# A change to a kernel

A Trainium2 kernel in Tile for eight cores. Each change is traced through the code before it is run; then its result is given, and at the end why.

## The inputs

From the reference program:

~~~python
kernel_name = 'mk_macaron_d1_jaxref_r8_90a7e0'
_drawn_inputs = setup_float32
def setup_float32(seed: int=0):
    np.random.seed(seed)
    _w = jnp.asarray
    def _L0_attn_setup():
        import jax, jax.numpy as jnp
        import numpy as np
        N_HEAD = 16
        EPS = 1e-05
        ROPE_BASE = 10000.0
        key = jax.random.key(0)
        ks = jax.random.split(key, 6)
        B, T, C = (2, 256, 128)
        s = 0.02
        return {'x': jax.random.normal(ks[0], (B, T, C), dtype=jnp.float32), 'wq': jax.random.normal(ks[1], (C, C), dtype=jnp.float32) * s, 'wk': jax.random.normal(ks[2], (C, C), dtype=jnp.float32) * s, 'wv': jax.random.normal(ks[3], (C, C), dtype=jnp.float32) * s, 'wproj': jax.random.normal(ks[4], (C, C), dtype=jnp.float32) * s, 'g_rms': jnp.ones((C // N_HEAD,), dtype=jnp.float32)}
    _L0_attn_in = _L0_attn_setup()
    def _L0_ffn_setup():
        import jax, jax.numpy as jnp
        import numpy as np
        D_MODEL, D_FF, N_EXP = (128, 512, 8)
        key = jax.random.key(0)
        ks = jax.random.split(key, 8)
        s = lambda fan_in: 1.0 / np.sqrt(fan_in)
        x = jax.random.normal(ks[0], (4, 256, D_MODEL), dtype=jnp.float32)
        Wr = jax.random.uniform(ks[1], (N_EXP, D_MODEL), jnp.float32, -s(D_MODEL), s(D_MODEL))
        br = jax.random.uniform(ks[2], (N_EXP,), jnp.float32, -s(D_MODEL), s(D_MODEL))
        W1 = jax.random.uniform(ks[3], (N_EXP, D_FF, D_MODEL), jnp.float32, -s(D_MODEL), s(D_MODEL))
        b1 = jax.random.uniform(ks[4], (N_EXP, D_FF), jnp.float32, -s(D_MODEL), s(D_MODEL))
        W2 = jax.random.uniform(ks[5], (N_EXP, D_MODEL, D_FF), jnp.float32, -s(D_FF), s(D_FF))
        b2 = jax.random.uniform(ks[6], (N_EXP, D_MODEL), jnp.float32, -s(D_FF), s(D_FF))
        return {'x': x, 'Wr': Wr, 'br': br, 'W1': W1, 'b1': b1, 'W2': W2, 'b2': b2}
    _L0_ffn_in = _L0_ffn_setup()
    _d = {'L0_attn_x': _L0_attn_in['x'], 'L0_attn_wq': _L0_attn_in['wq'], 'L0_attn_wk': _L0_attn_in['wk'], 'L0_attn_wv': _L0_attn_in['wv'], 'L0_attn_wproj': _L0_attn_in['wproj'], 'L0_attn_g_rms': _L0_attn_in['g_rms'], 'L0_ffn_Wr': _L0_ffn_in['Wr'], 'L0_ffn_br': _L0_ffn_in['br'], 'L0_ffn_W1': _L0_ffn_in['W1'], 'L0_ffn_b1': _L0_ffn_in['b1'], 'L0_ffn_W2': _L0_ffn_in['W2'], 'L0_ffn_b2': _L0_ffn_in['b2']}
    _x0 = _d['L0_attn_x']
    _d['L0_attn_x'] = jax.random.normal(jax.random.fold_in(jax.random.key(0), 1), (16, 256, 128), dtype=_x0.dtype)
    del _x0
    return _d
def setup_float32(seed=0):
    import zlib
    import numpy as np
    out = dict(_drawn_inputs(seed))
    spreads = {'L0_attn_g_rms': (1.0, 0.6)}
    factors = {'L0_attn_wq': 6.196, 'L0_attn_wk': 8.0, 'L0_attn_wv': 5.443, 'L0_attn_wproj': 5.307}
    for name, (base, spread) in spreads.items():
        noise = np.random.default_rng([zlib.crc32(name.encode()), seed]).standard_normal(out[name].shape)
        drawn = base * np.exp(spread * noise) if base else spread * noise
        out[name] = jnp.asarray(drawn.astype(out[name].dtype))
    for name, factor in factors.items():
        out[name] = (out[name] * factor).astype(out[name].dtype)
    return out
def setup_inputs():
    return {k: jnp.asarray(v).astype(jnp.bfloat16) for k, v in setup_float32(0).items()}
~~~

## The kernel

This version passes the check below.

~~~python
import numpy as np
import ml_dtypes
import concourse.bass as bass
from concourse import mybir
F32 = mybir.dt.float32
BF16 = mybir.dt.bfloat16
F16 = mybir.dt.float16
OP = mybir.AluOpType
AF = mybir.ActivationFunctionType
AX = mybir.AxisListType
EPS = 1e-5
C1, C2 = 80, 96
G2MAX = 27.0
SH = 0.25
RSQ8 = float(1.0 / np.sqrt(8.0))
def input_shard_spec():
    m = ("core_a", "core_b", "hbm")
    return {"L0_attn_x": (m, None, None), "L0_ffn_W1": (m, None, None), "L0_ffn_W2": (m, None, None),
            "L0_ffn_b1": (m, None)}
def _tables():
    p = np.arange(128)
    inv = (1.0 / 10000.0 ** (np.arange(0, 8, 2, dtype=np.float32) / np.float32(8))).astype(np.float32)
    pos = (2 * p[:, None] + np.arange(2)[None, :]).astype(np.float32)
    fr = (pos[:, :, None] * inv).astype(np.float32)
    cos, sin = np.cos(fr), np.sin(fr)
    ct = np.concatenate([cos, cos], -1).reshape(128, 16)
    st = np.concatenate([sin, -sin], -1).reshape(128, 16)
    row0 = np.zeros((128, 128)); row0[0] = 1
    ce = np.zeros((128, 64)); ce[0, 0:32] = np.tile(C1 * np.arange(8), 4); ce[0, 32:64] = np.tile(C2 * np.arange(8), 4)
    cbf = np.concatenate([np.eye(128), p[:, None] < p[None, :], np.ones((128, 128)), row0, ce, ct, st], 1)
    hm = np.stack([((p // 8) % 4 == i) for i in range(4)], 1)
    return np.concatenate([cbf, hm], 1).astype(ml_dtypes.bfloat16)
def kernel(tc, ins, outs):
    nc = tc.nc
    cbf_np = _tables()
    NB = cbf_np.shape[1]
    cbf_d = nc.inline_tensor(cbf_np, name="cbf")
    V, S, P, T, G = nc.vector, nc.scalar, nc.sync, nc.tensor, nc.gpsimd
    GRP = [list(range(8))]
    with tc.tile_pool(name="sb", bufs=1) as sb, tc.tile_pool(name="wk", bufs=1) as wk, \
            tc.tile_pool(name="ps", bufs=1, space=bass.MemoryType.PSUM) as psp:
        uid = [0]
        def pst(b, dt=F32, nb=1):
            uid[0] += 1
            return psp.tile([128, nb * (512 if dt == F32 else 1024)], dt, name="pb%d_%d" % (b, uid[0]), offset=b * 2048)
        def copy(eng, out, in_):
            (S.copy if eng is S else eng.tensor_copy)(out, in_)
        x_in = ins["L0_attn_x"]
        xb = sb.tile([128, 4, 128], BF16, name="xb")
        cb = sb.tile([128, NB], BF16, name="cb")
        slotc = sb.tile([128, 16], F32, name="slotc")
        hm = sb.tile([128, 4], F32, name="hm")
        ident32 = sb.tile([128, 128], F32, name="ident32")
        iota = sb.tile([128, 8 * C2], F16, name="iota")
        wr = sb.tile([8, 128], BF16, name="wr")
        brb = sb.tile([128, 8], BF16, name="brb")
        gb = sb.tile([128, 8], BF16, name="gb")
        w1 = sb.tile([128, 4, 128], BF16, name="w1")
        w2 = sb.tile([128, 512], BF16, name="w2")
        b1c = sb.tile([128, 4], BF16, name="b1c")
        b2b = sb.tile([128, 1024], BF16, name="b2b")
        wqkv = sb.tile([128, 4, 128], BF16, name="wqkv")
        S.preload_act_table_set("natural_log_exp_and_others")
        P.dma_start(out=w1[:], in_=ins["L0_ffn_W1"][0, :, :].rearrange("(p c) d -> p c d", c=4))
        P.dma_start(out=b1c[:], in_=ins["L0_ffn_b1"][0, :].rearrange("(p c) -> p c", c=4))
        P.dma_start(out=cb[:], in_=cbf_d[:, :])
        P.dma_start(out=xb[:].rearrange("p (s j) d -> p s (j d)", s=2), in_=x_in[:, :, :].rearrange("s (p j) d -> p s (j d)", j=2))
        P.dma_start(out=wr[:], in_=ins["L0_ffn_Wr"][:, :])
        P.dma_start(out=w2[:], in_=ins["L0_ffn_W2"][0, :, :])
        P.dma_start(out=brb[:], in_=ins["L0_ffn_br"][:].partition_broadcast(128))
        P.dma_start(out=b2b[0:C2, :], in_=ins["L0_ffn_b2"][:, :].rearrange("e f -> (e f)").partition_broadcast(C2))
        for k, nm in enumerate(("wq", "wk", "wv", "wproj")):
            P.dma_start(out=wqkv[:, k, :], in_=ins["L0_attn_" + nm][:, :])
        P.dma_start(out=gb[:], in_=ins["L0_attn_g_rms"][:].partition_broadcast(128))
        ident, tri, ones, row0 = cb[:, 0:128], cb[:, 128:256], cb[:, 256:384], cb[:, 384:512]
        ce, ct, st = cb[:, 512:576], cb[:, 576:592], cb[:, 592:608]
        for k, c in enumerate((C1, C2)):
            G.iota(slotc[:, 8 * k:8 * k + 8], [[c, 8]], base=0, channel_multiplier=1, allow_small_or_imprecise_dtypes=True)
        G.iota(iota[:], [[1, 8 * C2]], base=0, channel_multiplier=0, allow_small_or_imprecise_dtypes=True)
        epst = sb.tile([128, 1], F32, name="epst")
        V.memset(epst[:], EPS)
        mhalf = sb.tile([128, 1], F32, name="mhalf")
        V.memset(mhalf[:], -0.5)
        I32 = mybir.dt.int32
        cnt = sb.tile([128, 4, 8], F32, name="cnt")
        cap = sb.tile([128, 4, 8], F32, name="cap")
        bad = sb.tile([128, 44], F32, name="bad")
        bsum = sb.tile([128, 4], F32, name="bsum")
        badm = sb.tile([16, 1], F32, name="badm")
        bade = sb.tile([16, 8, 1], F32, name="bade")
        badi = sb.tile([16, 1], I32, name="badi")
        G.memset(cap[:, 0:2, :], float(C1))
        G.memset(cap[:, 2:4, :], float(C2))
        def check_g():
            G.tensor_tensor(bad[:, 36:44], gb[:], gb[:], OP.mult)
            G.tensor_scalar(bad[:, 36:44], bad[:, 36:44], G2MAX, None, OP.is_gt)
        def check_routes():
            V.tensor_tensor(bad[:, 0:32], cnt[:].rearrange("p r e -> p (r e)"), cap[:].rearrange("p r e -> p (r e)"), OP.is_gt)
            V.tensor_reduce(bsum[:], cnt[:], AX.X, OP.add)
            V.tensor_scalar(bad[:, 32:36], bsum[:], 256.0, None, OP.not_equal)
            V.tensor_reduce(badm[:], bad[0:16, :], AX.X, OP.max)
        vaug = [sb.tile([128, 2, 16, 9], BF16, name="vaug%d" % s) for s in range(2)]
        for s in range(2):
            G.memset(vaug[s][:], 1.0)
        G.tensor_copy(hm[:], cb[:, 608:612])
        G.tensor_copy(ident32[:], ident)
        wrT = sb.tile([128, 8], F32, name="wrT")
        wrTb = sb.tile([128, 8], BF16, name="wrTb")
        wrc = sb.tile([128, 8], F32, name="wrc")
        wrhi = sb.tile([128, 8], BF16, name="wrhi")
        wrlo = sb.tile([128, 8], BF16, name="wrlo")
        def prep_router():
            t = pst(2, BF16)
            T.transpose(t[:, 0:8], wr[:], ident[0:8, 0:8])
            S.copy(wrTb[:], t[:, 0:8])
            S.copy(wrT[:], t[:, 0:8])
            yield
            t = pst(6)
            T.matmul(t[:, 0:8], ones, wrTb[:], start=True, stop=True)
            yield
            V.scalar_tensor_tensor(wrc[:], t[:, 0:8], -1.0 / 128, wrT[:], OP.mult, OP.add)
            yield
            V.tensor_copy(wrhi[:], wrc[:])
            yield
            V.tensor_tensor(wrlo[:], wrc[:], wrhi[:], OP.subtract)
            yield
        w1T = sb.tile([128, 8, 512], BF16, name="w1T")
        w2T = sb.tile([128, 8, 512], BF16, name="w2T")
        w1m = sb.tile([128, 512], BF16, name="w1m")
        w2m = sb.tile([128, 512], BF16, name="w2m")
        w1f = sb.tile([128, 4, 128], BF16, name="w1f")
        rs = sb.tile([128, 4], F32, name="rs")
        ident2 = sb.tile([128, 128], BF16, name="ident2")
        b1k = sb.tile([128, 4], F32, name="b1k")
        junk = sb.tile([128, 128], BF16, name="junk")
        def prep_w1a():
            V.tensor_reduce(rs[:, 0:2], w1[:, 0:2, :], AX.X, OP.add)
            V.tensor_scalar(b1k[:], b1c[:], 1.0 / (128 * SH), None, OP.mult)
            for c in (2, 3):
                S.activation(junk[:], w1[:, c, :], AF.Copy, scale=-1.0 / 128, accum_out=rs[:, c:c + 1])
            V.scalar_tensor_tensor(rs[:, 0:2], rs[:, 0:2], -1.0 / 128, b1k[:, 0:2], OP.mult, OP.add)
            V.tensor_tensor(rs[:, 2:4], rs[:, 2:4], b1k[:, 2:4], OP.add)
            for c in range(4):
                if c < 2:
                    V.tensor_scalar(w1f[:, c, :], w1[:, c, :], rs[:, c:c + 1], None, OP.add)
                else:
                    S.activation(w1f[:, c, :], w1[:, c, :], AF.Identity, bias=rs[:, c:c + 1])
        def prep_w2():
            t = pst(7, BF16)
            w2v = w2[:].rearrange("d (p c) -> d c p", c=4)
            for c in range(4):
                T.transpose(t[:, c * 128:(c + 1) * 128], w2v[:, c, :], ident)
            S.copy(w2m[:], t[:, 0:512])
        def prep_w1b():
            t = [pst(3, BF16), pst(4, BF16)]
            for c in range(4):
                T.transpose(t[c // 2][:, (c % 2) * 128:(c % 2 + 1) * 128], w1f[:, c, :], ident)
            V.tensor_copy(w1m[:, 0:256], t[0][:, 0:256])
            S.copy(w1m[:, 256:512], t[1][:, 0:256])
        def send_w():
            with tc.collective(replica_groups=GRP, shared_outs=[w1T[:], w2T[:]], sems=2) as cc:
                sa, sb_ = cc.sems
                cc.remote_dma_broadcast_einops(w1T[:], w1m[:], remote_sem=sa, repeat="R p f -> S p R f")
                cc.remote_dma_broadcast_einops(w2T[:], w2m[:], remote_sem=sb_, repeat="R p f -> S p R f")
                cc.wait_inc(sa, 16, acquire=[w1T[:]])
                cc.wait_inc(sb_, 16, acquire=[w2T[:]])
        wT = sb.tile([128, 4, 128], BF16, name="wT")
        wall = sb.tile([128, 640], BF16, name="wall")
        gct = sb.tile([128, 2, 8], BF16, name="gct")
        gst = sb.tile([128, 2, 8], BF16, name="gst")
        gsw = sb.tile([128, 8], BF16, name="gsw")
        wphi = sb.tile([128, 8], BF16, name="wphi")
        wplo = sb.tile([128, 8], BF16, name="wplo")
        def prep_attn():
            t = pst(3, BF16)
            for k in range(4):
                T.transpose(t[:, k * 128:(k + 1) * 128], wqkv[:, k, :], ident)
            V.tensor_copy(wT[:].rearrange("p k d -> p (k d)"), t[:, 0:512])
            yield
            t = pst(0)
            wv = wT[:].rearrange("p k d -> p (k d)")
            T.matmul(t[:, 0:384], ones, wv[:, 0:384], start=True, stop=True)
            T.matmul(t[:, 384:392], wqkv[:, 3, :], wrhi[:], start=True, stop=False)
            T.matmul(t[:, 384:392], wqkv[:, 3, :], wrlo[:], start=False, stop=True)
            V.scalar_tensor_tensor(wall[:, 0:256], t[:, 0:256], -1.0 / 128, wv[:, 0:256], OP.mult, OP.add)
            V.scalar_tensor_tensor(wall[:, 512:640], t[:, 256:384], -1.0 / 128, wv[:, 256:384], OP.mult, OP.add)
            V.tensor_copy(wphi[:], t[:, 384:392])
            V.tensor_tensor(wplo[:], t[:, 384:392], wphi[:], OP.subtract)
            wv_ = wall[:, 0:256].rearrange("p (h a b) -> p h a b", a=2, b=4)
            ws_ = wall[:, 256:512].rearrange("p (h a b) -> p h a b", a=2, b=4)
            for a in range(2):
                G.tensor_copy(ws_[:, :, a, :], wv_[:, :, 1 - a, :])
            check_g()
            G.tensor_copy(gsw[:, 0:4], gb[:, 4:8])
            G.tensor_copy(gsw[:, 4:8], gb[:, 0:4])
            G.tensor_tensor(gct[:], ct.rearrange("p (j k) -> p j k", j=2), gb[:].unsqueeze(1).to_broadcast([128, 2, 8]), OP.mult)
            G.tensor_tensor(gst[:], st.rearrange("p (j k) -> p j k", j=2), gsw[:].unsqueeze(1).to_broadcast([128, 2, 8]), OP.mult)
            yield
        def warm(n):
            d = pst(4)
            for _ in range(n):
                T.matmul(d[:], ident, cb[:, 0:512], start=True, stop=True)
        def wt(s, shape, dt, name, bufs=1):
            return wk.tile(shape, dt, name=name + str(s), tag=name + str(s), bufs=bufs)
        def bnstats(s, X, n):
            mv = wt(s, [128, n, 2], F32, "mv")
            st6 = wt(s, [128, n, 6], F32, "st6")
            for i in range(n):
                V.bn_stats(st6[:, i, :], X[:, i, :])
            for i in range(n):
                V.bn_aggr(mv[:, i, :], st6[:, i, :])
            return mv
        def route(seqs, X, first, bk, out, C, f, xeng=None, dge=None, dbe=S, xpe=V, pool=False):
            s0, n = seqs[0], 2 * len(seqs)
            lnv = wt(s0, [128, n], F32, "lnv")
            rstd = wt(s0, [128, n], F32, "rstd")
            std = wt(s0, [128, n], F32, "std")
            mv = wt(s0, [128, n, 2], F32, "mv")
            st6 = wt(s0, [128, n, 6], F32, "st6")
            for i in range(n):
                V.bn_stats(st6[:, i, :], X[:, i, :])
                if first:
                    yield
            for i in range(n):
                V.bn_aggr(mv[:, i, :], st6[:, i, :])
            def rsd():
                S.activation(lnv[:], mv[:, :, 1], AF.Ln, bias=epst[:])
                S.activation(std[:], lnv[:], AF.Exp, scale=0.5)
                S.activation(rstd[:], lnv[:], AF.Exp, scale=-0.5)
            bias = wt(s0, [128, n, 8], F32, "lbias")
            if first:
                XT = wt(s0, [128, n * 128], BF16, "XT16")
                t = pst(bk[0], BF16)
                t2 = pst(bk[1], BF16)
                for i in range(n):
                    T.transpose((t if i < 2 else t2)[:, (i % 2) * 128:(i % 2 + 1) * 128], X[:, i, :], ident)
                S.copy(XT[:, 0:256], t[:, 0:256])
                V.tensor_copy(XT[:, 256:512], t2[:, 0:256])
                yield
                rsd()
                yield
                lgp = pst(bk[2])
                for i in range(n):
                    xt_i = XT[:, i * 128:(i + 1) * 128]
                    T.matmul(lgp[:, i * 8:i * 8 + 8], xt_i, wrhi[:], start=True, stop=False)
                    T.matmul(lgp[:, i * 8:i * 8 + 8], xt_i, wrlo[:], start=False, stop=True)
                V.tensor_tensor(bias[:], std[:].unsqueeze(2).to_broadcast([128, n, 8]), brb[:].unsqueeze(1).to_broadcast([128, n, 8]), OP.mult)
            else:
                yield
                lgp = lgy[s0]
                if pool:
                    ve = rsqrt_pool(s0, mv[:, :, 1], rstd[:])
                    yield
                    V.tensor_tensor(std[:], ve[:], rstd[:], OP.mult)
                else:
                    rsd()
                for i in range(n):
                    V.scalar_tensor_tensor(bias[:, i, :], brb[:], std[:, i:i + 1], lgx[s0][:, i, :], OP.mult, OP.add)
            nsh = wt(s0, [128, n], F32, "nsh")
            xh = wt(s0, [128, n, 128], BF16, "xh")
            lg = wt(s0, [128, n, 8], F32, "lg")
            V.tensor_tensor(lg[:], lgp[:, 0:8 * n].rearrange("p (i e) -> p i e", e=8), bias[:], OP.add)
            mx = wt(s0, [128, n], F32, "mx")
            V.tensor_reduce(mx[:], lg[:], AX.X, OP.max)
            oh = wt(s0, [128, n, 8], BF16, "oh")
            V.tensor_tensor(oh[:], lg[:], mx[:].unsqueeze(2).to_broadcast([128, n, 8]), OP.is_equal)
            V.scalar_tensor_tensor(nsh[:], std[:], -SH, mv[:, :, 0], OP.mult, OP.add)
            if first:
                V.scalar_tensor_tensor(nsh[:], nsh[:], -1.0, rstd[:], OP.mult, OP.mult)
                for i in range(n):
                    S.activation(xh[:, i, :], X[:, i, :], AF.Identity, bias=nsh[:, i:i + 1], scale=rstd[:, i:i + 1])
            else:
                for i in range(n):
                    xeng.tensor_scalar(xh[:, i, :], X[:, i, :], nsh[:, i:i + 1], rstd[:, i:i + 1], OP.subtract, OP.mult)
            yield
            rk = pst(bk[1] if first else bk[2])
            r = rk[:, 0:8 * n]
            T.matmul(r, row0, ce[:, 32 * f:32 * f + 8 * n], start=True, stop=False, skip_group_check=True)
            T.matmul(r, tri, oh[:].rearrange("p i e -> p (i e)"), start=False, stop=False, skip_group_check=True)
            for k in range(n // 2):
                T.matmul(rk[:, 16 * k + 8:16 * k + 16], ones, oh[:, 2 * k, :], start=False, stop=True, skip_group_check=True)
            for k in range(n // 2):
                for i in range(2):
                    T.matmul(lgp[:, 64 + 8 * k:72 + 8 * k], ones, oh[:, 2 * k + i, :], start=(i == 0), stop=(i == 1), skip_group_check=True)
            dm = wt(s0, [128, n, 8], F32, "dm")
            V.tensor_tensor(dm[:], r.rearrange("p (i e) -> p i e", e=8), oh[:], OP.mult)
            dest = wt(s0, [128, n], F32, "dest")
            V.tensor_reduce(dest[:], dm[:], AX.X, OP.add)
            V.tensor_copy(cnt[:, 2 * f + s0:2 * f + s0 + n // 2, :], lgp[:, 64:64 + 4 * n].rearrange("p (k e) -> p k e", e=8))
            yield
            Pm, dg = {}, {}
            for k, s in enumerate(seqs):
                Pm[s] = wt(s, [128, 2, 8 * C2], BF16, "Pm")[:, :, 0:8 * C]
                for i in range(2):
                    V.tensor_scalar(Pm[s][:, i, :], iota[:, 0:8 * C], dest[:, 2 * k + i:2 * k + i + 1], None, OP.is_equal)
                out[s] = (wt(s, [128, 8 * C2], BF16, "xps"), wt(s, [128, 256], F16, "db"))
                if not first:
                    yield
                    dg[s] = dest_diag(s, dest[:, 2 * k:2 * k + 2], dge)
            if first:
                for k, s in enumerate(seqs):
                    dg[s] = dest_diag(s, dest[:, 2 * k:2 * k + 2], V if k == 0 else G)
            yield
            for k, s in enumerate(seqs):
                xp = [pst(bk[3 * k])[:, 0:4 * C], pst(bk[3 * k + 1])[:, 0:4 * C]]
                def gather(h, i):
                    T.matmul(xp[h], xh[:, 2 * k + i, :], Pm[s][:, i, h * 4 * C:(h + 1) * 4 * C], start=(i == 0), stop=(i == 1))
                dbp = pst(bk[3 * k + 2])
                def columns():
                    T.matmul(dbp[:, 0:256], ones, dg[s][:].rearrange("p i t -> p (i t)"), start=True, stop=True)
                if first:
                    for i in range(2):
                        for h in range(2):
                            gather(h, i)
                    columns()
                    copy(S, out[s][0][:, 0:4 * C], xp[0])
                    copy(xpe if k == 0 else S, out[s][0][:, 4 * C:8 * C], xp[1])
                    copy(dbe if k == 0 else V, out[s][1][:], dbp[:, 0:256])
                else:
                    gather(0, 0)
                    gather(0, 1)
                    copy(S, out[s][0][:, 0:4 * C], xp[0])
                    yield
                    gather(1, 0)
                    gather(1, 1)
                    copy(xpe, out[s][0][:, 4 * C:8 * C], xp[1])
                    yield
                    columns()
                    copy(dbe, out[s][1][:], dbp[:, 0:256])
                yield
        def dest_diag(s, d2, eng):
            dg = wt(s, [128, 2, 128], F16, "dg")
            for i in range(2):
                eng.tensor_scalar(dg[:, i, :], ident, d2[:, i:i + 1], None, OP.mult)
            return dg
        def unperm(s, db, C, f, gset=(3, 7), per=3):
            pt_ = wt(s, [C2, 8, 256], BF16, "PT")
            PT[s] = pt_
            order = [e for e in range(8) if e in gset] + [e for e in range(8) if e not in gset]
            for n, e in enumerate(order):
                (G if e in gset else V).tensor_scalar(pt_[0:C, e, :], db[0:C, :], slotc[0:C, 8 * f + e:8 * f + e + 1], None, OP.is_equal)
                if n >= len(gset) and (n - len(gset)) % per == per - 1:
                    yield
            yield
        rt, qk, yv, PT, xb1, lgx, lgy = {}, {}, {}, {}, {}, {}, {}
        class Experts:
            def __init__(self, s, xps, hb, yb, ub, C, X=None):
                self.s, self.xps, self.hb, self.yb, self.C, self.X = s, xps, hb, yb, C, X
                self.un, self.hT, self.ysb, self.n = pst(ub), {}, {}, 0
                self.out = self.un[:, 0:256]
            def H(self, es, eng):
                C = self.C
                for e in es:
                    hp = pst(self.hb[e % len(self.hb)])
                    for c in range(4):
                        T.matmul(hp[:, c * C:(c + 1) * C], w1T[:, e, c * 128:(c + 1) * 128], self.xps[:, e * C:(e + 1) * C], start=True, stop=True)
                    hT = wt(self.s, [128, 4 * C2], BF16, "hT", 8)[:, 0:4 * C]
                    if eng is S:
                        S.activation(hT, hp[:, 0:4 * C], AF.Relu)
                    else:
                        V.tensor_scalar(hT, hp[:, 0:4 * C], 0.0, None, OP.max)
                    self.hT[e] = hT
            def Y(self, ep, eng):
                C = self.C
                yp = pst(self.yb[ep % len(self.yb)])
                bias = eng is S
                if bias:
                    T.matmul(yp[0:C, 0:256], row0[0:C2, 0:C], b2b[0:C2, ep * 256:(ep + 1) * 256], start=True, stop=False, skip_group_check=True)
                for k in range(2):
                    e = 2 * ep + k
                    for c in range(4):
                        T.matmul(yp[0:C, k * 128:(k + 1) * 128], self.hT[e][:, c * C:(c + 1) * C], w2T[:, e, c * 128:(c + 1) * 128],
                                 start=(c == 0 and not bias), stop=(c == 3), skip_group_check=True)
                ysb = wt(self.s, [C2, 256], BF16, "ysb", 4)[0:C]
                if bias:
                    S.copy(ysb, yp[0:C, 0:256])
                else:
                    V.tensor_tensor(ysb, yp[0:C, 0:256], b2b[0:C, ep * 256:(ep + 1) * 256], OP.add)
                self.ysb[ep] = ysb
            def R(self):
                for i in range(2):
                    T.matmul(self.un[:, i * 128:(i + 1) * 128], ident2[:], self.X[:, i, :], start=(i == 0), stop=False, skip_group_check=True)
                self.n = 1
            def U(self, ep):
                for i in range(2):
                    for k in range(2):
                        e = 2 * ep + k
                        T.matmul(self.un[:, i * 128:(i + 1) * 128], PT[self.s][0:self.C, e, i * 128:(i + 1) * 128], self.ysb[ep][:, k * 128:(k + 1) * 128],
                                 start=(self.n == 0), stop=(ep == 3 and k == 1 and i == 1), skip_group_check=True)
                        self.n += 1
        fl = lambda a: a.rearrange("p i d -> p (i d)")
        def rsqrt_pool(s, var, out):
            ve = wt(s, [128, 2], F32, "ve")
            V.tensor_scalar(ve[:], var, EPS, None, OP.add)
            G.tensor_tensor(out, ve[:], mhalf[:].to_broadcast([128, 2]), OP.pow)
            return ve
        def attn_prep(s, un, x1, tb, qb, vb, ttb, res, lean):
            x1b = wt(s, [128, 2, 128], BF16, "x1b")
            S.activation(fl(x1b[:]), un, AF.Copy, scale=0.5)
            if not lean:
                V.tensor_scalar(fl(x1[:]), un, 0.5, None, OP.mult)
            yield
            t = pst(tb, BF16)
            for i in range(2):
                T.transpose(t[:, i * 128:(i + 1) * 128], x1b[:, i, :], ident)
            xT = wt(s, [128, 256], BF16, "xT")
            copy(V if lean else S, xT[:], t[:, 0:256])
            xb1[s] = (x1b, xT)
            yield
            if lean:
                V.tensor_scalar(fl(x1[:]), un, 0.5, None, OP.mult)
            qk_, sw_ = pst(qb), pst(qb + 1)
            vp = pst(vb)
            mv = bnstats(s, x1, 2)
            epv = wt(s, [128, 2], F32, "epv")
            V.tensor_scalar(epv[:], mv[:, :, 1], EPS, EPS * EPS, OP.mult, OP.add)
            rstd = wt(s, [128, 2], F32, "rstd")
            if lean:
                rsqrt_pool(s, mv[:, :, 1], rstd[:])
            hv = lambda a: a.rearrange("p (h d) -> p h d", d=8)
            hv2 = lambda a: a.rearrange("p (j h d) -> p j h d", j=2, d=8)
            tb3 = lambda a: a.unsqueeze(2).to_broadcast([128, 2, 32, 8])
            sq = wt(s, [128, 512], BF16, "sq")
            m1 = wt(s, [128, 2, 32, 8], BF16, "m1")
            m2 = wt(s, [128, 2, 32, 8], BF16, "m2")
            for i in range(2):
                T.matmul(qk_[:, i * 256:(i + 1) * 256], xT[:, i * 128:(i + 1) * 128], wall[:, 0:256], start=True, stop=True)
            if lean:
                V.tensor_copy(m1[:].rearrange("p j h d -> p (j h d)"), qk_[:])
                V.tensor_tensor(sq[:], m1[:].rearrange("p j h d -> p (j h d)"), m1[:].rearrange("p j h d -> p (j h d)"), OP.mult)
                m3 = wt(s, [128, 2, 32, 8], BF16, "m3")
                G.tensor_tensor(m3[:], m1[:], tb3(gct[:]), OP.mult)
                m1 = m3
                yield
            else:
                S.activation(sq[:], qk_[:], AF.Square)
            for i in range(2):
                T.matmul(sw_[:, i * 256:(i + 1) * 256], xT[:, i * 128:(i + 1) * 128], wall[:, 256:512], start=True, stop=True)
            V.tensor_tensor(m2[:], hv2(sw_[:]), tb3(gst[:]), OP.mult)
            if lean:
                yield
            for i in range(2):
                T.matmul(vp[:, i * 128:(i + 1) * 128], xT[:, i * 128:(i + 1) * 128], wall[:, 512:640], start=True, stop=True)
            ss = wt(s, [128, 2, 32], F32, "ss")
            V.tensor_reduce(ss[:], hv2(sq[:]), AX.X, OP.add)
            rinv = wt(s, [128, 2, 32], F32, "rinv")
            if lean:
                for i in range(2):
                    V.tensor_scalar(ss[:, i, :], ss[:, i, :], 0.125, epv[:, i:i + 1], OP.mult, OP.add)
            yield
            if lean:
                S.activation(rinv[:], ss[:], AF.Ln)
            else:
                for i in range(2):
                    S.activation(rinv[:, i, :], ss[:, i, :], AF.Ln, bias=epv[:, i:i + 1], scale=0.125)
            S.activation(rinv[:], rinv[:], AF.Exp, scale=-0.5)
            if not lean:
                V.tensor_tensor(m1[:], hv2(qk_[:]), tb3(gct[:]), OP.mult)
            V.tensor_tensor(m1[:], m1[:], m2[:], OP.add)
            qr = wt(s, [128, 2, 256], BF16, "qr")
            V.tensor_tensor(qr[:].rearrange("p j (h d) -> p j h d", d=8), m1[:], rinv[:].unsqueeze(3).to_broadcast([128, 2, 32, 8]), OP.mult)
            if not lean:
                lnv = wt(s, [128, 2], F32, "lnv")
                S.activation(lnv[:], mv[:, :, 1], AF.Ln, bias=epst[:])
                S.activation(rstd[:], lnv[:], AF.Exp, scale=-0.5)
            yield
            tt = [pst(b, BF16) for b in ttb]
            for k in (1, 0):
                for i in range(2):
                    T.transpose(tt[k][:, i * 128:(i + 1) * 128], qr[:, i, k * 128:(k + 1) * 128], ident)
            qT = wt(s, [128, 256], BF16, "qT")
            kT = wt(s, [128, 4, 256], BF16, "kT")
            if not lean:
                S.copy(qT[:], tt[0][:, 0:256])
            res[s] = (qT, kT)
            kr = wt(s, [128, 256], BF16, "kr")
            V.tensor_copy(kr[:], tt[1][:, 0:256])
            if lean:
                V.tensor_copy(qT[:], tt[0][:, 0:256])
            for v in range(4):
                (V if lean or v < 2 else G).tensor_scalar(kT[:, v, :], kr[:], hm[:, v:v + 1], None, OP.mult)
            for i in range(2):
                V.tensor_scalar(vaug[s][:, i, :, 0:8], hv(vp[:, i * 128:(i + 1) * 128]), rstd[:, i:i + 1], None, OP.mult)
            yield
        def logits_x1(s, x1, tbk, mbk, eng):
            x1b, xT = xb1[s]
            xl = wt(s, [128, 2, 128], BF16, "xl")
            G.tensor_tensor(fl(xl[:]), fl(x1[:]), fl(x1b[:]), OP.subtract)
            yield
            t = pst(tbk, BF16)
            for i in range(2):
                T.transpose(t[:, i * 128:(i + 1) * 128], xl[:, i, :], ident)
            xlT = wt(s, [128, 256], BF16, "xlT")
            copy(eng, xlT[:], t[:, 0:256])
            yield
            m = pst(mbk)
            for i in range(2):
                c = slice(i * 128, (i + 1) * 128)
                o_ = m[:, 8 * i:8 * i + 8]
                T.matmul(o_, xT[:, c], wrhi[:], start=True, stop=False)
                T.matmul(o_, xT[:, c], wrlo[:], start=False, stop=False)
                T.matmul(o_, xlT[:, c], wrhi[:], start=False, stop=True)
            lgx[s] = wt(s, [128, 2, 8], F32, "lgx")
            V.tensor_copy(lgx[s][:].rearrange("p i e -> p (i e)"), m[:, 0:16])
            yield
        def attn_core(s, qT, kT, cbk, ub, res):
            yp = pst(ub)
            ypv = yp[:, 0:288].rearrange("p (j h d) -> p j h d", j=2, d=9)
            res[s] = ypv
            pts = {}
            def scores(p):
                v, rp = p // 2, p % 2
                sc = pst(cbk[p % 2], nb=2)
                for js in range(2):
                    for q in range(2):
                        r = 2 * rp + q
                        T.matmul(sc[:, q * 512 + js * 256:q * 512 + (js + 1) * 256],
                                 kT[32 * r:32 * r + 32, v, js * 128:(js + 1) * 128], qT[32 * r:32 * r + 32, :],
                                 start=True, stop=True, tile_position=(32 * r, 0))
                pt = wt(s, [128, 2, 2, 2, 128], BF16, "pt", 3)
                S.activation(pt[:].rearrange("p a b c d -> p (a b c d)"), sc[:], AF.Exp, scale=RSQ8)
                pts[p] = pt
            def pv(p):
                v, rp = p // 2, p % 2
                for q in range(2):
                    h = (2 * rp + q) * 4 + v
                    for jt in range(2):
                        for js in range(2):
                            T.matmul(ypv[:, jt, h, :], pts[p][:, q, js, jt, :], vaug[s][:, js, h, :], start=(js == 0), stop=(js == 1))
            return scores, pv
        def attn_out(s, ypv, x1, x2, tb, pb):
            rec = wt(s, [128, 2, 16], F32, "rec")
            V.reciprocal(rec[:], ypv[:, :, :, 8])
            yn = wt(s, [128, 2, 128], BF16, "yn")
            V.tensor_tensor(yn[:].rearrange("p j (h d) -> p j h d", d=8), ypv[:, :, :, 0:8], rec[:].unsqueeze(3).to_broadcast([128, 2, 16, 8]), OP.mult)
            yield
            t = pst(tb, BF16)
            for j in range(2):
                T.transpose(t[:, j * 128:(j + 1) * 128], yn[:, j, :], ident)
            yield
            yT = wt(s, [128, 256], BF16, "yT")
            V.tensor_copy(yT[:], t[:, 0:256])
            pr = pst(pb)
            for j in range(2):
                T.matmul(pr[:, j * 128:(j + 1) * 128], yT[:, j * 128:(j + 1) * 128], wT[:, 3, :], start=True, stop=True)
            lgy[s] = pst(tb)
            for j in range(2):
                T.matmul(lgy[s][:, 8 * j:8 * j + 8], yT[:, j * 128:(j + 1) * 128], wphi[:], start=True, stop=False)
                T.matmul(lgy[s][:, 8 * j:8 * j + 8], yT[:, j * 128:(j + 1) * 128], wplo[:], start=False, stop=True)
            yield
            V.tensor_tensor(x2[:], pr[:, 0:256].rearrange("p (j d) -> p j d", j=2), x1[:], OP.add)
            yield
        x1 = [sb.tile([128, 2, 128], F32, name="x1%d" % s) for s in range(2)]
        x2 = [sb.tile([128, 2, 128], F32, name="x2%d" % s) for s in range(2)]
        xs = [xb[:, 2 * s:2 * s + 2, :] for s in range(2)]
        every = [sb.tile([128, 8, 256], BF16, name="every%d" % s) for s in range(2)]
        again = [sb.tile([128, 8, 256], BF16, name="again%d" % s) for s in range(2)]
        mine = [sb.tile([128, 256], BF16, name="mine%d" % s) for s in range(2)]
        o = outs[0]
        ov = o[:, :, :].rearrange("(r s) (p j) d -> s p r (j d)", s=2, j=2)
        def send_flags():
            with tc.collective(replica_groups=GRP, shared_outs=[bade[:]], sems=1) as cc:
                (sem,) = cc.sems
                cc.remote_dma_broadcast_einops(bade[:], badm[:], remote_sem=sem, repeat="R p f -> S p R f")
                cc.wait_inc(sem, 16, acquire=[bade[:]])
        def send(s, every):
            halves = [slice(0, 64), slice(64, 128)]
            with tc.collective(replica_groups=GRP, shared_outs=[every[:]], sems=2) as cc:
                for q, sem in zip(halves, cc.sems):
                    cc.remote_dma_broadcast_einops(every[q], mine[s][q], remote_sem=sem, repeat="R p f -> S p R f")
                for q, sem in zip(halves, cc.sems):
                    cc.wait_inc(sem, 16, acquire=[every[q]])
            for q in halves:
                P.dma_start(out=ov[s, q], in_=every[q])
        def run(g, n=1):
            for _ in range(n):
                if next(g, 0) == 0:
                    return False
            return True
        def drain(g):
            while run(g):
                pass
        def fin(s, g):
            V.scalar_tensor_tensor(mine[s][:], g, 0.5, fl(x2[s][:]), OP.mult, OP.add)
        ET = mybir.EngineType
        with tc.manual_schedule(engines={ET.PE, ET.DVE, ET.Activation}):
            prep_w1a()
            S.activation(ident2[:], ident, AF.Copy, scale=2.0)
            pr = prep_router()
            r = route([0, 1], xb, True, (0, 1, 2, 5, 6, 7), rt, C1, 0)
            run(pr)
            run(r)
            prep_w1b()
            run(pr)
            run(r)
            run(pr)
            run(r)
            run(pr)
            run(r)
            run(pr)
            run(r)
            run(r)
            prep_w2()
            send_w()
            run(r)
            warm(2)
            run(r)
            warm(1)
            w = prep_attn()
            run(r)
            run(r)
            e0 = Experts(0, rt[0][0], (0, 1, 2), (2, 3), 4, C1, xs[0])
            e1 = Experts(1, rt[1][0], (5, 6), (3, 6), 7, C1, xs[1])
            u0 = unperm(0, rt[0][1], C1, 0)
            u1 = unperm(1, rt[1][1], C1, 0, (1, 3, 5, 7), 2)
            e0.H((0, 1, 2, 3, 4, 5), S)
            drain(u0)
            run(r)
            e0.R()
            e0.H((6, 7), S)
            run(w)
            e0.Y(0, V)
            e1.H((0, 1), S)
            e0.Y(1, V)
            run(w)
            e0.U(0)
            e1.H((2,), S)
            e0.Y(2, V)
            e0.U(1)
            e1.H((3,), S)
            e0.Y(3, V)
            e0.U(2)
            e1.H((4,), S)
            run(u1)
            e0.U(3)
            a0 = attn_prep(0, e0.out, x1[0], 2, 0, 4, (2, 5), qk, False)
            run(a0)
            e1.H((5,), S)
            e1.R()
            run(a0)
            run(u1)
            e1.H((6, 7), S)
            run(a0)
            l0 = logits_x1(0, x1[0], 1, 5, S)
            run(l0)
            e1.Y(0, S)
            run(a0)
            e1.Y(1, S)
            e1.U(0)
            e1.Y(2, S)
            e1.U(1)
            e1.Y(3, S)
            run(a0)
            run(l0)
            e1.U(2)
            e1.U(3)
        with tc.manual_schedule(engines={ET.PE, ET.DVE, ET.Activation}):
            s0, v0 = attn_core(0, *qk[0], (2, 0), 4, yv)
            a1 = attn_prep(1, e1.out, x1[1], 6, 5, 7, (5, 6), qk, True)
            run(a1)
            s0(0)
            run(l0)
            run(a1)
            s0(1)
            run(a1)
            s0(2)
            v0(0)
            run(a1)
            s0(3)
            v0(1)
            run(a1)
            s0(4)
            v0(2)
            run(a1)
            s0(5)
            v0(3)
            s0(6)
            v0(4)
            drain(a1)
            s0(7)
            v0(5)
            s1, v1 = attn_core(1, *qk[1], (2, 5), 7, yv)
            s1(0)
            v0(6)
            v0(7)
            o0 = attn_out(0, yv[0], x1[0], x2[0], 0, 1)
            run(o0)
            l1 = logits_x1(1, x1[1], 1, 1, V)
            run(l1)
            s1(1)
            s1(2)
            run(o0)
            v1(0)
            s1(3)
            run(o0)
            v1(1)
            drain(o0)
            r0 = route([0], x2[0], False, (0, 1, 4), rt, C2, 1, V, V, V, S, True)
            run(r0, 2)
            s1(4)
            v1(2)
            run(l1)
            s1(5)
            run(l1)
            run(r0)
            v1(3)
            s1(6)
            v1(4)
            s1(7)
            run(r0)
            v1(5)
            v1(6)
            run(r0)
            v1(7)
            o1 = attn_out(1, yv[1], x1[1], x2[1], 5, 6)
            run(o1)
            run(r0, 2)
            run(o1)
            run(r0)
            run(o1)
            e0 = Experts(0, rt[0][0], (0, 1), (2, 3), 4, C2)
            e0.H((0, 1), S)
            run(o1)
            r1 = route([1], x2[1], False, (5, 6, 7), rt, C2, 1, G, V, V, V)
            run(r1)
            run(r0)
            run(r1)
            u0 = unperm(0, rt[0][1], C2, 1, (3, 5, 7), 2)
            e0.H((2, 3), S)
            e0.Y(0, S)
            e0.H((4, 5), S)
            run(r1)
            run(u0)
            e0.Y(1, S)
            e0.H((6, 7), S)
            run(r1)
            run(u0)
            e0.U(0)
            run(r1, 2)
            run(r1)
            run(u0)
            run(r1)
            e0.Y(2, S)
            e0.U(1)
            e1 = Experts(1, rt[1][0], (0, 1, 5, 6), (2, 3), 7, C2)
            u1 = unperm(1, rt[1][1], C2, 1, (3, 5, 6, 7), 2)
            e1.H((0, 1), S)
            e0.Y(3, S)
            e1.H((2, 3), V)
            e0.U(2)
            e1.H((4,), S)
            e0.U(3)
            e1.H((5,), S)
            check_routes()
            e1.Y(0, V)
            fin(0, e0.out)
            run(u1)
            e1.Y(1, V)
            e1.H((6, 7), S)
            run(u1)
            e1.U(0)
            e1.Y(2, V)
            e1.U(1)
            e1.Y(3, V)
            e1.U(2)
            e1.U(3)
            fin(1, e1.out)
        send_flags()
        send(0, every[0])
        send(1, every[1])
        V.tensor_reduce(badi[:], bade[:].rearrange("p r f -> p (r f)"), AX.X, OP.max)
        anybad = nc.values_load(badi[0:1, 0:1], min_val=0, max_val=1)
        sl = lambda shape, dt, name: wk.tile(shape, dt, name="slow_" + name, tag="slow_" + name)
        def ffn_exact(X):
            mv, st6 = sl([128, 2, 2], F32, "mv"), sl([128, 2, 6], F32, "st6")
            lnv, std, rstd, nsh = (sl([128, 2], F32, k) for k in ("lnv", "std", "rstd", "nsh"))
            xh, xhT, XT = sl([128, 2, 128], BF16, "xh"), sl([128, 256], BF16, "xhT"), sl([128, 256], F32, "XT")
            lg, w8, sel = sl([128, 2, 8], F32, "lg"), sl([128, 8], F32, "w8"), sl([128, 2, 8], F32, "sel")
            mx, acc, un = sl([128, 2], F32, "mx"), sl([128, 2, 128], F32, "acc"), sl([128, 256], F32, "un")
            for i in range(2):
                V.bn_stats(st6[:, i, :], X[:, i, :])
                V.bn_aggr(mv[:, i, :], st6[:, i, :])
            S.activation(lnv[:], mv[:, :, 1], AF.Ln, bias=epst[:])
            S.activation(std[:], lnv[:], AF.Exp, scale=0.5)
            S.activation(rstd[:], lnv[:], AF.Exp, scale=-0.5)
            V.scalar_tensor_tensor(nsh[:], std[:], -SH, mv[:, :, 0], OP.mult, OP.add)
            t, t32, lgp = pst(0, BF16), pst(1), pst(2)
            for i in range(2):
                V.tensor_scalar(xh[:, i, :], X[:, i, :], nsh[:, i:i + 1], rstd[:, i:i + 1], OP.subtract, OP.mult)
                T.transpose(t[:, i * 128:(i + 1) * 128], xh[:, i, :], ident)
                T.transpose(t32[:, i * 128:(i + 1) * 128], X[:, i, :], ident32[:])
            S.copy(xhT[:], t[:, 0:256])
            V.tensor_copy(XT[:], t32[:, 0:256])
            for i in range(2):
                T.matmul(lgp[:, 8 * i:8 * i + 8], XT[:, i * 128:(i + 1) * 128], wrc[:], start=True, stop=True)
            V.tensor_tensor(lg[:], std[:].unsqueeze(2).to_broadcast([128, 2, 8]), brb[:].unsqueeze(1).to_broadcast([128, 2, 8]), OP.mult)
            V.tensor_tensor(lg[:], lgp[:, 0:16].rearrange("p (i e) -> p i e", e=8), lg[:], OP.add)
            V.tensor_scalar(w8[:], iota[:, 0:8], -1.0, 8.0, OP.mult, OP.add)
            V.tensor_reduce(mx[:], lg[:], AX.X, OP.max)
            V.tensor_tensor(sel[:], lg[:], mx[:].unsqueeze(2).to_broadcast([128, 2, 8]), OP.is_equal)
            V.tensor_tensor(lg[:], sel[:], w8[:].unsqueeze(1).to_broadcast([128, 2, 8]), OP.mult)
            V.tensor_reduce(mx[:], lg[:], AX.X, OP.max)
            V.tensor_tensor(sel[:], lg[:], mx[:].unsqueeze(2).to_broadcast([128, 2, 8]), OP.is_equal)
            V.memset(acc[:], 0.0)
            for e in range(8):
                hp, yp = [pst(2), pst(3)], pst(4 + e % 2)
                hT = sl([128, 4, 256], BF16, "hT")
                for c in range(4):
                    T.matmul(hp[c // 2][:, (c % 2) * 256:(c % 2 + 1) * 256], w1T[:, e, c * 128:(c + 1) * 128], xhT[:], start=True, stop=True)
                for k in range(2):
                    S.activation(hT[:, 2 * k:2 * k + 2, :].rearrange("p c t -> p (c t)"), hp[k][:], AF.Relu)
                for i in range(2):
                    y = yp[:, i * 128:(i + 1) * 128]
                    T.matmul(y, row0[0:C2, :], b2b[0:C2, e * 128:(e + 1) * 128], start=True, stop=False, skip_group_check=True)
                    for c in range(4):
                        T.matmul(y, hT[:, c, i * 128:(i + 1) * 128], w2T[:, e, c * 128:(c + 1) * 128], start=False, stop=(c == 3), skip_group_check=True)
                    V.scalar_tensor_tensor(acc[:, i, :], y, sel[:, i, e:e + 1], acc[:, i, :], OP.mult, OP.add)
            V.scalar_tensor_tensor(un[:], fl(X[:]), 2.0, fl(acc[:]), OP.mult, OP.add)
            return un
        def attn_exact(s, un):
            drain(attn_prep(s, un[:], x1[s], 2, 0, 4, (2, 3), qk, False))
            qT, kT = qk[s]
            yp = pst(7)
            ypv = yp[:, 0:288].rearrange("p (j h d) -> p j h d", j=2, d=9)
            for h in range(16):
                r, v = h // 4, h % 4
                for j in range(2):
                    sc, tp = pst(2 * j), pst(2 * j + 1, BF16)
                    mx, pe, pT = sl([128, 1], F32, "smx"), sl([128, 256], BF16, "pe"), sl([128, 256], BF16, "pT")
                    T.matmul(sc[:, 0:256], qT[32 * r:32 * r + 32, j * 128:(j + 1) * 128], kT[32 * r:32 * r + 32, v, :],
                             start=True, stop=True, tile_position=(32 * r, 0))
                    V.tensor_reduce(mx[:], sc[:, 0:256], AX.X, OP.max)
                    V.tensor_scalar(mx[:], mx[:], -RSQ8, None, OP.mult)
                    S.activation(pe[:], sc[:, 0:256], AF.Exp, scale=RSQ8, bias=mx[:])
                    for js in range(2):
                        T.transpose(tp[:, js * 128:(js + 1) * 128], pe[:, js * 128:(js + 1) * 128], ident)
                    V.tensor_copy(pT[:], tp[:, 0:256])
                    for js in range(2):
                        T.matmul(ypv[:, j, h, :], pT[:, js * 128:(js + 1) * 128], vaug[s][:, js, h, :], start=(js == 0), stop=(js == 1))
            drain(attn_out(s, ypv, x1[s], x2[s], 0, 1))
        with tc.If(anybad > 0, preferred_fallthrough_block=False):
            for s in range(2):
                xf = sl([128, 2, 128], F32, "xf")
                V.tensor_copy(xf[:], xs[s])
                attn_exact(s, ffn_exact(xf))
                un = ffn_exact(x2[s])
                V.tensor_scalar(mine[s][:], un[:], 0.5, None, OP.mult)
                send(s, again[s])
~~~

## The check

Each version is built for the chip and then run in the instruction-level simulator with its race detector on. The run must end, and the outputs must be finite and agree with the reference within bounds. A version can fail by a data race, a semaphore race, a deadlock, NaN or inf, wrong values, a read of memory that it has not written, or a refusal by the build. The simulator fills memory that was never written with NaN and refuses most reads of bytes that still belong to an earlier tile. Tile gives a tile its slot at its first write; tiles of one tag take their slots in the order in which the code first writes them, while other ready work may be reordered; a deadlock over slots is found when the kernel is built.

## Change 1, to the kernel above

~~~diff
--- before.py
+++ after.py
@@ -721,26 +721,26 @@
             e0 = Experts(0, rt[0][0], (0, 1), (2, 3), 4, C2)
             e0.H((0, 1), S)
             run(o1)
-            r1 = route([1], x2[1], False, (5, 6, 7), rt, C2, 1, G, V, V, V)
+            r1 = route([1], x2[1], False, (5, 6, 7), rt, C2, 1, V, V, V, V)
             run(r1)
             run(r0)
+            u0 = unperm(0, rt[0][1], C2, 1, (3, 5, 7), 2)
+            run(u0)
             run(r1)
-            u0 = unperm(0, rt[0][1], C2, 1, (3, 5, 7), 2)
             e0.H((2, 3), S)
             e0.Y(0, S)
             e0.H((4, 5), S)
             run(r1)
-            run(u0)
             e0.Y(1, S)
             e0.H((6, 7), S)
             run(r1)
-            run(u0)
             e0.U(0)
             run(r1, 2)
             run(r1)
             run(u0)
             run(r1)
             e0.Y(2, S)
+            run(u0)
             e0.U(1)
             e1 = Experts(1, rt[1][0], (0, 1, 5, 6), (2, 3), 7, C2)
             u1 = unperm(1, rt[1][1], C2, 1, (3, 5, 6, 7), 2)
~~~

### Trace

1. The diff in order.
   - `r1 = route([1], x2[1], False, (5, 6, 7), ...)` changes its first engine argument from G to V. This is `xeng`, which writes tile `xh` (tag xh1).
   - The creation of `u0 = unperm(0, rt[0][1], C2, 1, (3, 5, 7), 2)` moves above the second `run(r1)`, and a first `run(u0)` follows it directly. It touches tag PT0 (one slot), `db` and `slotc`.
   - Two `run(u0)` calls vanish from among the H and Y calls. One comes back after `e0.Y(2, S)`.
   - No PSUM bank, semaphore call or shape changes.

2. Does `rt[0][1]` hold the new data when the early `run(u0)` reads it? The yields of r0 (one sequence, not first, pool True) are counted as follows:
   - 1 after the statistics, 2 after `rsqrt_pool`, 3 after `xh`, 4 after `cnt`
   - 5 after `Pm`, 6 after `dest_diag`
   - 7 and 8 after the two gathers, 9 after `columns()` and `copy(dbe, out[s][1][:], dbp[:, 0:256])`

   The calls are `run(r0, 2)` (2), three single runs (3, 4, 5), `run(r0, 2)` (7), one run beside o1 (8), and the one after `run(r1)` (9). That ninth call is directly above the new `u0` line. The `db` copy is therefore traced before the read, and `out[s]` was rebound at trip 5, so `rt[0][1]` names the second-half tile.

3. Which engines read `db`, and is there an order? Trip 9 writes it on V, since `dbe` is V. Trip 1 of u0 reads it on G for e = 3, 5, 7 and on V for 0, 1. Both are tracked reads after a write, so Tile makes the waits, G included. G is outside the manual schedule list, but its ops still depend on the copy.

4. Are three trips of u0 enough, and does each U come after its slices? `order` is 3, 5, 7, 0, 1, 2, 4, 6. With `per=2` and `len(gset)=3`, a yield falls at n=4 and n=6, and a last one at the end.
   - Trip 1 writes 3, 5, 7, 0, 1. Trip 2 writes 2, 4. Trip 3 writes 6.
   - New positions: trip 1 before the second `run(r1)`; trip 2 at the retained `run(u0)` after `e0.U(0)`; trip 3 after `e0.Y(2, S)`, before `e0.U(1)`.
   - U(0) reads 0 and 1, both from trip 1. U(1) reads 2 and 3 (trips 2 and 1). U(2) reads 4 and 5 (trips 2 and 1). U(3) reads 6 and 7 (trips 3 and 1).

   Every slice is written in trace order before its matmul. Rows `0:C` with C = 96 = C2 fill the whole tile.

5. Can the one PT0 slot block? The first-half PT0 is read by the `e0.U(0)` to `e0.U(3)` calls of the first schedule block. All of those precede this point on PE and wait on nothing later. The earlier first write of the new PT0 waits for those readers, which complete without it.

6. Could moving u0 forward on the in-order V queue make a cycle? V now has r1 trip 1, the `db` copy, the compares for 0 and 1, then r1 trip 2. The copy waits for `columns()` on PE, whose inputs `dg` came from V at trip 6. PE ahead of it holds `e0.H((0, 1), S)`, needing `xps` from trip 7 and S for Relu. Nothing there waits on the moved compares. V stalls a little, but no wait points forward.

7. Is the move of r1's `xh` to V legal? `xeng.tensor_scalar(xh[:, i, :], X[:, i, :], nsh[:, i:i + 1], rstd[:, i:i + 1], OP.subtract, OP.mult)` takes an SBUF fp32 tile and two fp32 pointer scalars, one dtype as the Trainium skill's VectorE page requires, all starting at partition 0. The neighbour just before on V is the write of `nsh`. That page warns that a same-engine read-after-write needs a semaphore; here the tiles are tracked, so Tile supplies it. `rstd` comes from S in `rsd()`, also tracked. The gathers on PE read `xh` at trips 6 and 7, later in order.

8. Does r1 still run all eight trips? Without pool, its yields are 8. The runs are 1, 1, 1, 1, 2, 1, 1, total 8, with the last before `e1 = Experts(1, rt[1][0], ...)`. `u1` reads `rt[1][1]` after that. Bank 4 (r0's `dbp`, then e0's `un`) is also unmoved: the `db` copy still precedes `e0.U(0)`.

9. Weighing: the riskiest new access is the early compare's read of `db` in trip 1 of u0. It is closed by r0's ninth trip, `copy(dbe, out[s][1][:], dbp[:, 0:256])`, directly ahead. The trip count of u0 remains three and covers each U. Values are unchanged save for the engine that forms `xh` by the same two fp32 operations. The forecast is a pass, with a small remainder for unseen scheduling effects.

Verdict before the run: it passes the check (chance of passing: 95 in 100).

### Result

The version passed the check.

## Why change 1 passed

A near version read memory that it had not written, or went out of bounds:

~~~text
concourse.bass_interp.WorkerFailure: Worker process crashed during simulation: 1 (exit code 1), 2 (exit code 1), 3 (exit code 1), 4 (exit code 1), 5 (exit code 1), 6 (exit code 1), 7 (exit code 1), 8 (exit code 1)
Worker 1 raised RuntimeError: Attempt to read data for sbuf tensor PT0_1136 (id: 196) accessed memory that's potentially conflicting with
- PT0_367 (line 204, id: 90)
(The other workers' errors are in this exception's `raised`, and on stderr.)
~~~

From that version to this one:

~~~diff
--- before.py
+++ after.py
@@ -741,4 +741,5 @@
             run(r1)
             e0.Y(2, S)
+            run(u0)
             e0.U(1)
             e1 = Experts(1, rt[1][0], (0, 1, 5, 6), (2, 3), 7, C2)
~~~

The easiest place to break was the trip count of `u0`. With `gset` (3, 5, 7) and `per=2`, `order` is 3, 5, 7, 0, 1, 2, 4, 6. The generator yields after 1 and after 4, then once at the end. Trip 1 therefore writes slices 3, 5, 7, 0, 1; trip 2 writes 2, 4; trip 3 writes 6.

This version has three calls: one beside the moved creation, the retained one after `e0.U(0)`, and `run(u0)` after `e0.Y(2, S)`. Every slice is thus written before the `U` that reads it, the last being slice 6 before `e0.U(3)`.

The near version differs only by lacking that last `run(u0)`, so slice 6 was never written in the second use. Its message says a read of PT0_1136 met bytes that still belong to PT0_367, the earlier tile of the same one-slot tag. The message does not name the reading instruction; by the code, only the two matmuls of `e0.U(3)` with e = 6 read a slice left unwritten.

The rule comes from the generator code and from the checker's refusal of bytes left by an earlier tile. The early start is safe because the ninth trip of `r0` emits `copy(dbe, out[s][1][:], dbp[:, 0:256])` just ahead of it, and `xh` on the vector engine keeps the same two fp32 operations.

On a chip. No chip run of this version is shown, and a pass in the simulator leaves that open.

The trace in hindsight. The forecast was right. Step 4 decided it: it unrolled `u0` into three trips, placed each before the `U` that reads its slices, and gave slice 6 to trip 3, exactly what the near version lost. Recounting gives nine yields in r0, eight in r1 and three in u0, as steps 2, 8 and 4 state. What step 2 names the "ninth call" is the ninth trip of r0, made by the seventh call. The pass settles the doubts of step 5 on the single PT0 slot and of step 6 on a cycle through the vector queue. Step 7 leaned on Tile tracking the dependencies of `nsh` and `rstd`, which the pass agrees with. No step rested on left-out lines.

To carry over. When calls that advance a generator are moved or removed, count its yields and match each trip's writes to the reads after it; one missing final trip that still holds a write leaves a slice unwritten, here holding the bytes of the tag's earlier tile.
